# A change to a kernel

A Trainium2 kernel in Tile for eight cores. Each change is traced through the code before it is run; then its result is given, and at the end why.

## The inputs

From the reference program:

~~~python
kernel_name = 'mk_conv_preact_d2_conv_nhwc16_8150a6'
_drawn_inputs = setup_float32
def setup_float32(seed: int = 0):
    np.random.seed(seed)
    _w = jnp.asarray
    def _rec_inputs():
        import jax
        import jax.numpy as jnp
        _gk = jax.random.key(0)
        x = -7.109e-05 + 0.9999 * jax.random.normal(jax.random.fold_in(_gk, 1), (64, 256, 256, 16), jnp.float32)
        return x
    x = _rec_inputs()
    def _L0_conv_setup():
        import jax, jax.numpy as jnp
        import numpy as np
        from jax import lax
        N, H, W, C = (64, 256, 256, 16)
        O, K = (16, 3)
        key = jax.random.key(0)
        k_in, k_u, k_v, k_w = jax.random.split(key, 4)
        u = jax.random.normal(k_u, (O, K), dtype=jnp.float32) * np.sqrt(2.0 / (O + K)).astype(np.float32)
        v = jax.random.normal(k_v, (O, K), dtype=jnp.float32) * np.sqrt(2.0 / (O + K)).astype(np.float32)
        w = jax.random.normal(k_w, (O, C), dtype=jnp.float32) * np.sqrt(2.0 / (O + C)).astype(np.float32)
        b = jnp.zeros((O,), dtype=jnp.float32)
        inputs = jax.random.normal(k_in, (N, H, W, C), dtype=jnp.float32)
        return {'inputs': inputs, 'u': u, 'v': v, 'w': w, 'b': b}
    _L0_conv_all = _L0_conv_setup()
    _L0_conv_in = {k: v for k, v in _L0_conv_all.items() if k in ('u', 'v', 'w', 'b', )}
    del _L0_conv_all
    def _L1_conv_setup():
        import jax, jax.numpy as jnp
        import numpy as np
        from jax import lax
        N, H, W, C = (64, 256, 256, 16)
        O, K = (16, 3)
        key = jax.random.key(0)
        k_in, k_u, k_v, k_w = jax.random.split(key, 4)
        u = jax.random.normal(k_u, (O, K), dtype=jnp.float32) * np.sqrt(2.0 / (O + K)).astype(np.float32)
        v = jax.random.normal(k_v, (O, K), dtype=jnp.float32) * np.sqrt(2.0 / (O + K)).astype(np.float32)
        w = jax.random.normal(k_w, (O, C), dtype=jnp.float32) * np.sqrt(2.0 / (O + C)).astype(np.float32)
        b = jnp.zeros((O,), dtype=jnp.float32)
        inputs = jax.random.normal(k_in, (N, H, W, C), dtype=jnp.float32)
        return {'inputs': inputs, 'u': u, 'v': v, 'w': w, 'b': b}
    _L1_conv_all = _L1_conv_setup()
    _L1_conv_in = {k: v for k, v in _L1_conv_all.items() if k in ('u', 'v', 'w', 'b', )}
    del _L1_conv_all
    return {
        "x": x,
        "L0_conv_u": _L0_conv_in["u"],
        "L0_conv_v": _L0_conv_in["v"],
        "L0_conv_w": _L0_conv_in["w"],
        "L0_conv_b": _L0_conv_in["b"],
        "L1_conv_u": _L1_conv_in["u"],
        "L1_conv_v": _L1_conv_in["v"],
        "L1_conv_w": _L1_conv_in["w"],
        "L1_conv_b": _L1_conv_in["b"],
    }
def setup_float32(seed=0):
    import zlib
    import numpy as np
    out = dict(_drawn_inputs(seed))
    spreads = {'L0_conv_b': (0.0, 0.1), 'L1_conv_b': (0.0, 0.1)}
    factors = {}
    for name, (base, spread) in spreads.items():
        noise = np.random.default_rng([zlib.crc32(name.encode()), seed]).standard_normal(out[name].shape)
        drawn = base * np.exp(spread * noise) if base else spread * noise
        out[name] = jnp.asarray(drawn.astype(out[name].dtype))
    for name, factor in factors.items():
        out[name] = (out[name] * factor).astype(out[name].dtype)
    return out
def setup_inputs():
    return {k: jnp.asarray(v).astype(jnp.bfloat16) for k, v in setup_float32(0).items()}
~~~

## The kernel

This version passes the check below.

~~~python
from contextlib import ExitStack
import numpy as np
from concourse import mybir, bass
from concourse.libnrt import PhysicalAddress, get_dma_mask_from_physical, logical_to_physical_core_id
F32 = mybir.dt.float32
BF = mybir.dt.bfloat16
ALU = mybir.AluOpType
ACTF = mybir.ActivationFunctionType
POOL = mybir.EngineType.Pool
PERIODS = 9
def input_shard_spec():
    return {}
def _tables():
    p = np.arange(128)
    r, wi, c = p // 64, (p // 16) % 4, p % 16
    mc = (c[:, None] == np.arange(16)[None]).astype(np.float32)
    wo = np.arange(6) - 1
    mu = np.zeros((128, 3, 6), np.float32)
    for j in range(3):
        mu[:, j, :] = (wi[:, None] - wo[None] + 1) == j
    mv = np.zeros((128, 3, 3), np.float32)
    for i in range(3):
        for ro in range(2):
            mv[:, i, ro] = (r - ro + 1) == i
        mv[:, i, 2] = np.where(r == 0, i == 2, i == 0)
    mg = np.zeros((128, 2, 32), np.float32)
    for g in range(8):
        mg[:, :, g * 4 : g * 4 + 4] = ((c // 2) == g)[:, None, None]
    ident = np.eye(128, dtype=np.float32)
    return np.concatenate([a.reshape(128, -1) for a in (mc, mu, mv, mg, ident)], axis=1)
def kernel(tc, ins, outs):
    nc = tc.nc
    x, out = ins["x"], outs[0]
    ov = out[:].rearrange("n (p r) w c -> n p r (w c)", r=2)
    pid = nc.sync.partition_id()
    tab = _tables()
    tabd = nc.inline_tensor(tab, name="tables")
    groups = [list(range(8))]
    def image(k, r):
        if k < 4:
            return 8 * k + r
        if k < 8:
            return 31 + 7 * (k - 4) + r if r else None
        return {1: 61, 2: 62, 3: 63, 4: 60}.get(r)
    def image_index(k):
        if k < 4:
            return pid + 8 * k
        if k < 8:
            return pid + (31 + 7 * (k - 4))
        return (pid & 3) + 60
    with (
        tc.sbuf_pool(name="const", bufs=1) as const,
        tc.sbuf_pool(name="xp", bufs=1) as xp,
        tc.sbuf_pool(name="op", bufs=4) as op,
        tc.sbuf_pool(name="sm", bufs=2) as sm,
        tc.psum_pool(name="ptp", bufs=2) as ptp,
        tc.psum_pool(name="pcv", bufs=3) as pcv,
        ExitStack() as late,
    ):
        setup_pool = tc.sbuf_pool(name="setup", bufs=1)
        su = setup_pool.__enter__()
        nc.scalar.preload_act_table(ACTF.Sqrt)
        X = {}
        XB = [xp.tile([128, 2, 4096], BF, name=f"x{i}") for i in range(4)]
        def load(k, parts):
            X[k] = XB[k % 4]
            src = x[bass.ds(image_index(k), 1)].rearrange("n (p r) w c -> (n p) r (w c)", r=2)
            def go():
                n = 4096 // parts
                for h in range(parts):
                    nc.sync.dma_start(out=X[k][:, :, h * n : (h + 1) * n], in_=src[:, :, h * n : (h + 1) * n])
            if k < 4:
                go()
            else:
                with tc.If(pid > 0):
                    go()
        load(0, 4)
        T = su.tile([128, tab.shape[1]], F32, name="T")
        nc.scalar.dma_start(out=T[:], in_=tabd[:])
        us = su.tile([128, 2, 16, 3], BF, name="us")
        vs = su.tile([128, 2, 16, 3], BF, name="vs")
        ws = su.tile([128, 2, 16, 16], BF, name="ws")
        bs = su.tile([128, 2, 16], BF, name="bs")
        for L in range(2):
            for t, nm in ((us, "u"), (vs, "v"), (ws, "w")):
                src = ins[f"L{L}_conv_{nm}"][:, :].flatten().rearrange("(o f) -> o f", o=1)
                nc.scalar.dma_start(out=t[:, L].rearrange("p a b -> p (a b)"), in_=src.broadcast_to([128, src.shape[1]]))
            src = ins[f"L{L}_conv_b"][:].rearrange("(o f) -> o f", o=1)
            nc.scalar.dma_start(out=bs[:, L], in_=src.broadcast_to([128, 16]))
        for k in range(1, 4):
            load(k, 2)
        o = 0
        mc = T[:, o : o + 16]
        o += 16
        mu = T[:, o : o + 18].rearrange("p (j w) -> p j w", j=3)
        o += 18
        mv = T[:, o : o + 9].rearrange("p (i r) -> p i r", i=3)
        o += 9
        mgt = const.tile([128, 2, 32], F32, name="mgt")
        mg = mgt[:]
        nc.gpsimd.tensor_copy(out=mg, in_=T[:, o : o + 64].rearrange("p (s g) -> p s g", s=2))
        o += 64
        ident = const.tile([128, 128], BF, name="ident")
        nc.gpsimd.tensor_copy(out=ident[:], in_=T[:, o : o + 128])
        ones = const.tile([128, 128], BF, name="ones")
        nc.gpsimd.memset(ones[:], 1.0 / 128)
        onesf = const.tile([128, 128], F32, name="onesf")
        nc.gpsimd.memset(onesf[:], 1.0 / 512)
        epst = const.tile([128, 1], F32, name="epst")
        nc.gpsimd.memset(epst[:], 1e-5)
        sts = [const.tile([128, 2, 8, 4], F32, name=f"st{i}") for i in range(2)]
        for t in sts:
            nc.gpsimd.memset(t[:], 0.0)
        junk = const.tile([128, 2, 128, 2], BF, name="junk")
        XTs = [const.tile([128, 64, 132], BF, name=f"xt{i}") for i in range(2)]
        for xt in XTs:
            nc.gpsimd.memset(xt[:, :, 1:2], 0.0)
            nc.gpsimd.memset(xt[:, :, 130:131], 0.0)
        Ws, brow = [], []
        for L in range(2):
            wm = su.tile([128, 16, 16], F32, name="wm")
            nc.gpsimd.tensor_tensor(out=wm[:], in0=ws[:, L], in1=mc.unsqueeze(1).broadcast_to([128, 16, 16]), op=ALU.mult)
            A = su.tile([128, 16], F32, name="A")
            nc.vector.tensor_reduce(out=A[:], in_=wm[:], op=ALU.add, axis=mybir.AxisListType.X)
            U = su.tile([128, 6, 16], F32, name="U")
            V = su.tile([128, 3, 16], F32, name="V")
            for dst, m, src, n in ((U, mu, us, 6), (V, mv, vs, 3)):
                for j in range(3):
                    a = m[:, j, :].unsqueeze(2).broadcast_to([128, n, 16])
                    b = src[:, L, :, j].unsqueeze(1).broadcast_to([128, n, 16])
                    if j == 0:
                        nc.gpsimd.tensor_tensor(out=dst[:], in0=a, in1=b, op=ALU.mult)
                    else:
                        t = su.tile([128, 6, 16], F32, name="tmpw")
                        nc.gpsimd.tensor_tensor(out=t[:, :n], in0=a, in1=b, op=ALU.mult)
                        nc.gpsimd.tensor_tensor(out=dst[:], in0=dst[:], in1=t[:, :n], op=ALU.add)
            nc.gpsimd.tensor_tensor(out=V[:], in0=V[:], in1=A[:].unsqueeze(1).broadcast_to([128, 3, 16]), op=ALU.mult)
            W = const.tile([128, 3, 6, 16], BF, name=f"W{L}")
            for rr in range(3):
                nc.gpsimd.tensor_tensor(out=W[:, rr], in0=U[:], in1=V[:, rr].unsqueeze(1).broadcast_to([128, 6, 16]), op=ALU.mult)
            br = const.tile([128, 32, 16], BF, name=f"br{L}")
            nc.gpsimd.tensor_copy(out=br[:], in_=bs[:, L].unsqueeze(1).broadcast_to([128, 32, 16]))
            Ws.append(W)
            brow.append(br)
        setup_pool.__exit__(None, None, None)
        slp = late.enter_context(tc.sbuf_pool(name="sl", bufs=3, reuse_waits="tile"))
        NACT = 4
        def stat_ops(bn, st, xt, half, nact):
            v = xt[:].rearrange("p r (w c) -> p r w c", c=16)
            def one(g):
                src = v[:, :, half * 128 : (half + 1) * 128, 2 * g : 2 * g + 2]
                if g < 8 - nact:
                    nc.vector.bn_stats(out=bn[:, g, half, :], in_=src)
                else:
                    nc.scalar.activation(out=junk[:], in_=src, func=ACTF.Identity, scale=1.0 / 256, accum_out=st[:, 0, g, half : half + 1])
                    nc.scalar.activation(out=junk[:], in_=src, func=ACTF.Square, scale=1.0 / 16, accum_out=st[:, 1, g, half : half + 1])
            order = [g for p in zip(range(8 - nact), range(8 - nact, 8)) for g in p] if nact == 4 else list(range(8))
            return [lambda g=g: one(g) for g in order]
        def finish_stats(bn, st, nact):
            n = 8 - nact
            t = bn[:, :n].rearrange("p g h (e s) -> p (g h e) s", s=3)
            s0 = st[:, 0, :n].rearrange("p g k -> p (g k)")
            s1 = st[:, 1, :n].rearrange("p g k -> p (g k)")
            nc.vector.tensor_copy(out=s0, in_=t[:, :, 1])
            sq = sm.tile([128, 32], F32, name="sq")
            nc.vector.tensor_tensor(out=sq[:, : 4 * n], in0=t[:, :, 1], in1=t[:, :, 1], op=ALU.mult)
            nc.vector.scalar_tensor_tensor(out=s1, in0=t[:, :, 2], scalar=1.0 / 256, in1=sq[:, : 4 * n], op0=ALU.mult, op1=ALU.add)
            ps = ptp.tile([128, 2, 32], F32, name="pstat", tag="tp")
            nc.tensor.matmul(ps[:].rearrange("p a b -> p (a b)"), lhsT=onesf[:], rhs=st[:].rearrange("p a g b -> p (a g b)"), start=True, stop=True)
            pr = sm.tile([128, 2, 32], F32, name="pr")
            nc.vector.tensor_tensor(out=pr[:], in0=ps[:], in1=mg, op=ALU.mult)
            me = sm.tile([128, 2], F32, name="me")
            nc.vector.tensor_reduce(out=me[:], in_=pr[:], op=ALU.add, axis=mybir.AxisListType.X)
            var = sm.tile([128, 1], F32, name="var")
            nc.vector.scalar_tensor_tensor(out=var[:], in0=me[:, 0:1], scalar=me[:, 0:1], in1=me[:, 1:2], op0=ALU.mult, op1=ALU.subtract)
            nc.vector.tensor_scalar(out=var[:], in0=var[:], scalar1=-1.0, scalar2=0.0, op0=ALU.mult, op1=ALU.max)
            sd = sm.tile([128, 1], F32, name="sd")
            nc.scalar.activation(out=sd[:], in_=var[:], func=ACTF.Sqrt, bias=epst[:])
            rs = sm.tile([128, 1], F32, name="rs")
            nc.vector.reciprocal(out=rs[:], in_=sd[:])
            nb = sm.tile([128, 1], F32, name="nb")
            nc.vector.scalar_tensor_tensor(out=nb[:], in0=me[:, 0:1], scalar=-1.0, in1=rs[:], op0=ALU.mult, op1=ALU.mult)
            return rs, nb
        def transposes(i, xt, XT, rs, nb):
            tp = ptp.tile([128, 8, 128], BF, name="tp")
            for b in range(8):
                for r in range(2):
                    nc.tensor.transpose(out=tp[64 * r : 64 * r + 64, b], in_=xt[:, r, (8 * i + b) * 64 : (8 * i + b + 1) * 64], identity=ident[:])
            nc.scalar.activation(out=XT[:, 8 * i : 8 * i + 8, 2:130], in_=tp[:], func=ACTF.Identity, scale=rs[:], bias=nb[:])
        def conv(L, g, XT):
            ps = pcv.tile([128, 2, 512], F32, name="cps")
            W = Ws[L]
            for ro in range(2):
                nc.tensor.matmul(ps[:, ro], lhsT=ones[:], rhs=brow[L][:].rearrange("p a b -> p (a b)"), start=True, stop=False, skip_group_check=True)
            jobs = []
            for bi in range(-1, 9):
                b = 8 * g + bi
                if not 0 <= b < 64:
                    continue
                a, z = max(-1, -4 * bi), min(4, 31 - 4 * bi)
                jobs.append((b, (4 * bi + a) * 16, (4 * bi + z + 1) * 16, a + 1, z + 2))
            for b, c0, c1, a, z in jobs:
                for ro in range(2):
                    nc.tensor.matmul(ps[:, ro, c0:c1], lhsT=XT[:, b, 2:130], rhs=W[:, ro, a:z].rearrange("p a b -> p (a b)"), start=False, stop=False, skip_group_check=True)
            for n, (b, c0, c1, a, z) in enumerate(jobs):
                last = n == len(jobs) - 1
                nc.tensor.matmul(ps[:, 0, c0:c1], lhsT=XT[64:128, b, 1:129], rhs=W[64:128, 2, a:z].rearrange("p a b -> p (a b)"), start=False, stop=last, skip_group_check=True)
                nc.tensor.matmul(ps[:, 1, c0:c1], lhsT=XT[0:64, b, 3:131], rhs=W[0:64, 2, a:z].rearrange("p a b -> p (a b)"), start=False, stop=last, skip_group_check=True)
            return ps
        def gather(k, q, oc):
            senders = [r for r in range(1, 8) if image(k, r) is not None]
            slot = slp.tile([128, 7, 2, 1024], BF, name="slot")
            with tc.collective(replica_groups=groups, sems=1, shared_outs=[slot[:]], alternate_barrier_sems=True) as cc:
                for arm in tc.SwitchCoreId([POOL]):
                    rank = arm.logical % 8
                    base = arm.logical - rank
                    phys = [logical_to_physical_core_id(base + r, arm.node_id_4, trn_type="TRN2") for r in range(8)]
                    me = arm.pa.phys
                    if rank in senders:
                        pa = PhysicalAddress.from_phys(phys[0], node_id=arm.node_id_4)
                        cc.remote_dma(
                            slot[:, rank - 1],
                            oc[:],
                            remote_sem=cc.sems[0],
                            pid=pa.pnc,
                            routing_id=pa.rid,
                            dma_engine_mask=get_dma_mask_from_physical(me, phys[0]),
                        )
                    else:
                        cc.wait_entry_barrier(synchronizes=[slot[:]])
                        if rank == 0:
                            tot = sum(bin(get_dma_mask_from_physical(phys[r], me)).count("1") for r in senders)
                            cc.wait_inc(cc.sems[0], tot, acquire=[slot[:]])
            with tc.If(pid == 0):
                if image(k, 0) is not None:
                    nc.sync.dma_start(out=ov[image(k, 0), :, :, q * 1024 : (q + 1) * 1024], in_=oc[:])
                for r in senders:
                    nc.sync.dma_start(out=ov[image(k, r), :, :, q * 1024 : (q + 1) * 1024], in_=slot[:, r - 1])
        BN = {}
        def bnt(key):
            BN[key] = sm.tile([128, 8, 2, 6], F32, name=f"bn{key[1]}")
            return BN[key]
        def layer(L, k):
            XT = XTs[L]
            nact = NACT if L == 0 else 0
            norm = {}
            oc = {}
            def first():
                norm["s"] = finish_stats(BN.pop((k, L)), sts[L], nact)
                if L == 0:
                    bnt((k, 1))
                transposes(0, X[k], XT, *norm["s"])
            def step(g):
                if g < 7:
                    transposes(g + 1, X[k], XT, *norm["s"])
                ps = conv(L, g, XT)
                sl = slice(g * 512, (g + 1) * 512)
                if L == 0:
                    nc.vector.scalar_tensor_tensor(out=X[k][:, :, sl], in0=ps[:], scalar=0.0, in1=X[k][:, :, sl], op0=ALU.max, op1=ALU.add)
                    if g in (3, 7):
                        for f in stat_ops(BN[k, 1], sts[1], X[k], g // 4, 0):
                            f()
                else:
                    if g % 2 == 0:
                        oc["t"] = op.tile([128, 2, 1024], BF, name="oc")
                    o = oc["t"]
                    nc.vector.scalar_tensor_tensor(out=o[:, :, (g % 2) * 512 : (g % 2 + 1) * 512], in0=ps[:], scalar=0.0, in1=X[k][:, :, sl], op0=ALU.max, op1=ALU.add)
                    if g % 2 == 1:
                        gather(k, g // 2, o)
            return [first] + [lambda g=g: step(g) for g in range(8)]
        def stats0(k):
            bnt((k, 0))
            return stat_ops(BN[k, 0], sts[0], X[k], 0, NACT) + stat_ops(BN[k, 0], sts[0], X[k], 1, NACT)
        for f in stats0(0):
            f()
        for f in layer(0, 0):
            f()
        for f in stats0(1):
            f()
        for k in range(PERIODS):
            if 1 <= k and k + 3 < PERIODS:
                load(k + 3, 2)
            b = layer(1, k)
            a = layer(0, k + 1) if k + 1 < PERIODS else []
            s0 = stats0(k + 2) if k + 2 < PERIODS else []
            for i in range(max(len(a), len(b) + 1)):
                if i < len(a):
                    a[i]()
                if 1 <= i <= len(b):
                    b[i - 1]()
                for f in s0[2 * i : 2 * i + 2]:
                    f()
~~~

## The check

Each version is built for the chip and then run in the instruction-level simulator with its race detector on. The run must end, and the outputs must be finite and agree with the reference within bounds. A version can fail by a data race, a semaphore race, a deadlock, NaN or inf, wrong values, a read of memory that it has not written, or a refusal by the build. The simulator fills memory that was never written with NaN and refuses most reads of bytes that still belong to an earlier tile. Tile gives a tile its slot at its first write; tiles of one tag take their slots in the order in which the code first writes them, while other ready work may be reordered; a deadlock over slots is found when the kernel is built.

## Change 1, to the kernel above

~~~diff
--- before.py
+++ after.py
@@ -23,9 +23,9 @@
         for ro in range(2):
             mv[:, i, ro] = (r - ro + 1) == i
         mv[:, i, 2] = np.where(r == 0, i == 2, i == 0)
-    mg = np.zeros((128, 2, 32), np.float32)
+    mg = np.zeros((128, 2, 64), np.float32)
     for g in range(8):
-        mg[:, :, g * 4 : g * 4 + 4] = ((c // 2) == g)[:, None, None]
+        mg[:, :, g * 8 : g * 8 + 8] = ((c // 2) == g)[:, None, None]
     ident = np.eye(128, dtype=np.float32)
     return np.concatenate([a.reshape(128, -1) for a in (mc, mu, mv, mg, ident)], axis=1)
 def kernel(tc, ins, outs):
@@ -96,21 +96,18 @@
         o += 18
         mv = T[:, o : o + 9].rearrange("p (i r) -> p i r", i=3)
         o += 9
-        mgt = const.tile([128, 2, 32], F32, name="mgt")
+        mgt = const.tile([128, 2, 64], F32, name="mgt")
         mg = mgt[:]
-        nc.gpsimd.tensor_copy(out=mg, in_=T[:, o : o + 64].rearrange("p (s g) -> p s g", s=2))
-        o += 64
+        nc.gpsimd.tensor_copy(out=mg, in_=T[:, o : o + 128].rearrange("p (s g) -> p s g", s=2))
+        o += 128
         ident = const.tile([128, 128], BF, name="ident")
         nc.gpsimd.tensor_copy(out=ident[:], in_=T[:, o : o + 128])
         ones = const.tile([128, 128], BF, name="ones")
-        nc.gpsimd.memset(ones[:], 1.0 / 128)
+        nc.gpsimd.memset(ones[:], 1.0 / 64)
         onesf = const.tile([128, 128], F32, name="onesf")
         nc.gpsimd.memset(onesf[:], 1.0 / 512)
         epst = const.tile([128, 1], F32, name="epst")
         nc.gpsimd.memset(epst[:], 1e-5)
-        sts = [const.tile([128, 2, 8, 4], F32, name=f"st{i}") for i in range(2)]
-        for t in sts:
-            nc.gpsimd.memset(t[:], 0.0)
         junk = const.tile([128, 2, 128, 2], BF, name="junk")
         XTs = [const.tile([128, 64, 132], BF, name=f"xt{i}") for i in range(2)]
         for xt in XTs:
@@ -138,79 +135,110 @@
             W = const.tile([128, 3, 6, 16], BF, name=f"W{L}")
             for rr in range(3):
                 nc.gpsimd.tensor_tensor(out=W[:, rr], in0=U[:], in1=V[:, rr].unsqueeze(1).broadcast_to([128, 6, 16]), op=ALU.mult)
-            br = const.tile([128, 32, 16], BF, name=f"br{L}")
-            nc.gpsimd.tensor_copy(out=br[:], in_=bs[:, L].unsqueeze(1).broadcast_to([128, 32, 16]))
+            br = const.tile([128, 16], BF, name=f"br{L}")
+            nc.gpsimd.tensor_copy(out=br[:], in_=bs[:, L])
             Ws.append(W)
             brow.append(br)
         setup_pool.__exit__(None, None, None)
-        slp = late.enter_context(tc.sbuf_pool(name="sl", bufs=3, reuse_waits="tile"))
-        NACT = 4
-        def stat_ops(bn, st, xt, half, nact):
-            v = xt[:].rearrange("p r (w c) -> p r w c", c=16)
-            def one(g):
-                src = v[:, :, half * 128 : (half + 1) * 128, 2 * g : 2 * g + 2]
-                if g < 8 - nact:
-                    nc.vector.bn_stats(out=bn[:, g, half, :], in_=src)
-                else:
-                    nc.scalar.activation(out=junk[:], in_=src, func=ACTF.Identity, scale=1.0 / 256, accum_out=st[:, 0, g, half : half + 1])
-                    nc.scalar.activation(out=junk[:], in_=src, func=ACTF.Square, scale=1.0 / 16, accum_out=st[:, 1, g, half : half + 1])
-            order = [g for p in zip(range(8 - nact), range(8 - nact, 8)) for g in p] if nact == 4 else list(range(8))
-            return [lambda g=g: one(g) for g in order]
-        def finish_stats(bn, st, nact):
-            n = 8 - nact
-            t = bn[:, :n].rearrange("p g h (e s) -> p (g h e) s", s=3)
-            s0 = st[:, 0, :n].rearrange("p g k -> p (g k)")
-            s1 = st[:, 1, :n].rearrange("p g k -> p (g k)")
-            nc.vector.tensor_copy(out=s0, in_=t[:, :, 1])
-            sq = sm.tile([128, 32], F32, name="sq")
-            nc.vector.tensor_tensor(out=sq[:, : 4 * n], in0=t[:, :, 1], in1=t[:, :, 1], op=ALU.mult)
-            nc.vector.scalar_tensor_tensor(out=s1, in0=t[:, :, 2], scalar=1.0 / 256, in1=sq[:, : 4 * n], op0=ALU.mult, op1=ALU.add)
-            ps = ptp.tile([128, 2, 32], F32, name="pstat", tag="tp")
-            nc.tensor.matmul(ps[:].rearrange("p a b -> p (a b)"), lhsT=onesf[:], rhs=st[:].rearrange("p a g b -> p (a g b)"), start=True, stop=True)
-            pr = sm.tile([128, 2, 32], F32, name="pr")
-            nc.vector.tensor_tensor(out=pr[:], in0=ps[:], in1=mg, op=ALU.mult)
-            me = sm.tile([128, 2], F32, name="me")
-            nc.vector.tensor_reduce(out=me[:], in_=pr[:], op=ALU.add, axis=mybir.AxisListType.X)
-            var = sm.tile([128, 1], F32, name="var")
-            nc.vector.scalar_tensor_tensor(out=var[:], in0=me[:, 0:1], scalar=me[:, 0:1], in1=me[:, 1:2], op0=ALU.mult, op1=ALU.subtract)
-            nc.vector.tensor_scalar(out=var[:], in0=var[:], scalar1=-1.0, scalar2=0.0, op0=ALU.mult, op1=ALU.max)
-            sd = sm.tile([128, 1], F32, name="sd")
-            nc.scalar.activation(out=sd[:], in_=var[:], func=ACTF.Sqrt, bias=epst[:])
-            rs = sm.tile([128, 1], F32, name="rs")
-            nc.vector.reciprocal(out=rs[:], in_=sd[:])
-            nb = sm.tile([128, 1], F32, name="nb")
-            nc.vector.scalar_tensor_tensor(out=nb[:], in0=me[:, 0:1], scalar=-1.0, in1=rs[:], op0=ALU.mult, op1=ALU.mult)
-            return rs, nb
-        def transposes(i, xt, XT, rs, nb):
+        nearp = late.enter_context(tc.sbuf_pool(name="near", bufs=3, reuse_waits="tile"))
+        farp = late.enter_context(tc.sbuf_pool(name="far", bufs=3, reuse_waits="tile"))
+        class Stats:
+            def __init__(self, L, k, parts, nact):
+                self.xt, self.parts, self.nact, self.n = X[k], parts, nact, 8 - nact
+                self.e = 512 // parts
+                self.bn = sm.tile([128, 8, parts, 6], F32, name=f"bn{L}")
+                self.st = sm.tile([128, 2, 8, 2 * parts], F32, name=f"st{L}")
+                if nact:
+                    nc.gpsimd.memset(self.st[:, :, self.n :], 0.0)
+            def src(self, g, part):
+                w = 256 // self.parts
+                v = self.xt[:].rearrange("p r (w c) -> p r w c", c=16)
+                return v[:, :, part * w : (part + 1) * w, 2 * g : 2 * g + 2]
+            def dve(self, part):
+                return [lambda g=g: nc.vector.bn_stats(out=self.bn[:, g, part, :], in_=self.src(g, part)) for g in range(self.n)]
+            def act(self, part):
+                def one(g, f, i):
+                    c = 256.0 * 2 / self.parts
+                    w = 256 // self.parts
+                    nc.scalar.activation(
+                        out=junk[:, :, :w], in_=self.src(g, part), func=f, scale=1.0 / c if i == 0 else 1.0 / c**0.5,
+                        accum_out=self.st[:, i, g, part : part + 1],
+                    )
+                return [lambda g=g, i=i, f=f: one(g, f, i) for g in range(self.n, 8) for i, f in enumerate((ACTF.Identity, ACTF.Square))]
+            def p1(self):
+                n, m = self.n, self.n * 2 * self.parts
+                t = self.bn[:, :n].rearrange("p g h (e s) -> p (g h e) s", s=3)
+                s0 = self.st[:, 0, :n].rearrange("p g k -> p (g k)")
+                s1 = self.st[:, 1, :n].rearrange("p g k -> p (g k)")
+                nc.vector.tensor_copy(out=s0, in_=t[:, :, 1])
+                sq = sm.tile([128, 64], F32, name="sq")
+                nc.vector.tensor_tensor(out=sq[:, :m], in0=t[:, :, 1], in1=t[:, :, 1], op=ALU.mult)
+                nc.vector.scalar_tensor_tensor(out=s1, in0=t[:, :, 2], scalar=self.parts / 512.0, in1=sq[:, :m], op0=ALU.mult, op1=ALU.add)
+            def mm(self):
+                w = 16 * self.parts
+                self.ps = ptp.tile([128, 2, 64], F32, name="pstat", tag="tp")
+                rhs = self.st[:].rearrange("p a g b -> p (a g b)")
+                nc.tensor.matmul(self.ps[:].rearrange("p a b -> p (a b)")[:, : 2 * w], lhsT=onesf[:], rhs=rhs, start=True, stop=True)
+            def p2(self):
+                q = self.parts
+                pr = sm.tile([128, 2, 8, q * 2], F32, name=f"pr{q}")
+                psv = self.ps[:].rearrange("p a b -> p (a b)")[:, : 32 * q].rearrange("p (a g b) -> p a g b", a=2, g=8)
+                msk = mg.rearrange("p a (g b) -> p a g b", b=8)[:, :, :, : 2 * q]
+                self.me = sm.tile([128, 2], F32, name="me")
+                nc.vector.scalar_tensor_tensor(out=pr[:], in0=psv, scalar=2.0 / q, in1=msk, op0=ALU.mult, op1=ALU.mult)
+                nc.vector.tensor_reduce(out=self.me[:], in_=pr[:].rearrange("p a g b -> p a (g b)"), op=ALU.add, axis=mybir.AxisListType.X)
+                var = sm.tile([128, 1], F32, name="var")
+                me = self.me
+                nc.vector.scalar_tensor_tensor(out=var[:], in0=me[:, 0:1], scalar=me[:, 0:1], in1=me[:, 1:2], op0=ALU.mult, op1=ALU.subtract)
+                nc.vector.tensor_scalar(out=var[:], in0=var[:], scalar1=-1.0, scalar2=0.0, op0=ALU.mult, op1=ALU.max)
+                self.sd = sm.tile([128, 1], F32, name="sd")
+                nc.scalar.activation(out=self.sd[:], in_=var[:], func=ACTF.Sqrt, bias=epst[:])
+            def p3(self):
+                self.rs = sm.tile([128, 1], F32, name="rs")
+                nc.vector.reciprocal(out=self.rs[:], in_=self.sd[:])
+                self.nb = sm.tile([128, 1], F32, name="nb")
+                nc.vector.scalar_tensor_tensor(out=self.nb[:], in0=self.me[:, 0:1], scalar=-1.0, in1=self.rs[:], op0=ALU.mult, op1=ALU.mult)
+        ST = {}
+        def transposes(k, i):
             tp = ptp.tile([128, 8, 128], BF, name="tp")
             for b in range(8):
                 for r in range(2):
-                    nc.tensor.transpose(out=tp[64 * r : 64 * r + 64, b], in_=xt[:, r, (8 * i + b) * 64 : (8 * i + b + 1) * 64], identity=ident[:])
-            nc.scalar.activation(out=XT[:, 8 * i : 8 * i + 8, 2:130], in_=tp[:], func=ACTF.Identity, scale=rs[:], bias=nb[:])
-        def conv(L, g, XT):
-            ps = pcv.tile([128, 2, 512], F32, name="cps")
-            W = Ws[L]
-            for ro in range(2):
-                nc.tensor.matmul(ps[:, ro], lhsT=ones[:], rhs=brow[L][:].rearrange("p a b -> p (a b)"), start=True, stop=False, skip_group_check=True)
-            jobs = []
+                    nc.tensor.transpose(out=tp[64 * r : 64 * r + 64, b], in_=X[k][:, r, (8 * i + b) * 64 : (8 * i + b + 1) * 64], identity=ident[:])
+            return tp
+        def evacuate(L, k, i, tp):
+            s = ST[L, k]
+            nc.scalar.activation(out=XTs[L][:, 8 * i : 8 * i + 8, 2:130], in_=tp[:], func=ACTF.Identity, scale=s.rs[:], bias=s.nb[:])
+        def blocks(g):
             for bi in range(-1, 9):
                 b = 8 * g + bi
-                if not 0 <= b < 64:
-                    continue
-                a, z = max(-1, -4 * bi), min(4, 31 - 4 * bi)
-                jobs.append((b, (4 * bi + a) * 16, (4 * bi + z + 1) * 16, a + 1, z + 2))
-            for b, c0, c1, a, z in jobs:
+                if 0 <= b < 64:
+                    a, z = max(-1, -4 * bi), min(4, 31 - 4 * bi)
+                    yield b, (4 * bi + a) * 16, (4 * bi + z + 1) * 16, a + 1, z + 2
+        def conv_halves(L, g, ps):
+            W, XT = Ws[L], XTs[L]
+            br = brow[L][:].unsqueeze(1).broadcast_to([128, 32, 16])
+            nc.tensor.matmul(ps[:, 0], lhsT=ones[64:128, :], rhs=br[64:128], start=True, stop=False, skip_group_check=True)
+            nc.tensor.matmul(ps[:, 1], lhsT=ones[0:64, :], rhs=br[0:64], start=True, stop=False, skip_group_check=True)
+            for b, c0, c1, a, z in blocks(g):
+                nc.tensor.matmul(ps[:, 0, c0:c1], lhsT=XT[64:128, b, 1:129], rhs=W[64:128, 2, a:z].rearrange("p a b -> p (a b)"), start=False, stop=False, skip_group_check=True)
+                nc.tensor.matmul(ps[:, 1, c0:c1], lhsT=XT[0:64, b, 3:131], rhs=W[0:64, 2, a:z].rearrange("p a b -> p (a b)"), start=False, stop=False, skip_group_check=True)
+        def conv_main(L, g, ps):
+            W, XT = Ws[L], XTs[L]
+            jobs = list(blocks(g))
+            for n, (b, c0, c1, a, z) in enumerate(jobs):
                 for ro in range(2):
-                    nc.tensor.matmul(ps[:, ro, c0:c1], lhsT=XT[:, b, 2:130], rhs=W[:, ro, a:z].rearrange("p a b -> p (a b)"), start=False, stop=False, skip_group_check=True)
-            for n, (b, c0, c1, a, z) in enumerate(jobs):
-                last = n == len(jobs) - 1
-                nc.tensor.matmul(ps[:, 0, c0:c1], lhsT=XT[64:128, b, 1:129], rhs=W[64:128, 2, a:z].rearrange("p a b -> p (a b)"), start=False, stop=last, skip_group_check=True)
-                nc.tensor.matmul(ps[:, 1, c0:c1], lhsT=XT[0:64, b, 3:131], rhs=W[0:64, 2, a:z].rearrange("p a b -> p (a b)"), start=False, stop=last, skip_group_check=True)
-            return ps
+                    nc.tensor.matmul(ps[:, ro, c0:c1], lhsT=XT[:, b, 2:130], rhs=W[:, ro, a:z].rearrange("p a b -> p (a b)"), start=False, stop=n == len(jobs) - 1, skip_group_check=True)
+        def finish_layer(L, k, g, ps, oc):
+            sl = slice(g * 512, (g + 1) * 512)
+            o = X[k][:, :, sl] if L == 0 else oc[:, :, (g % 2) * 512 : (g % 2 + 1) * 512]
+            nc.vector.scalar_tensor_tensor(out=o, in0=ps[:], scalar=0.0, in1=X[k][:, :, sl], op0=ALU.max, op1=ALU.add)
+        turn = [0]
         def gather(k, q, oc):
             senders = [r for r in range(1, 8) if image(k, r) is not None]
-            slot = slp.tile([128, 7, 2, 1024], BF, name="slot")
-            with tc.collective(replica_groups=groups, sems=1, shared_outs=[slot[:]], alternate_barrier_sems=True) as cc:
+            halves = [[r for r in senders if r < 4], [r for r in senders if r >= 4]]
+            slots = [nearp.tile([128, 3, 2, 1024], BF, name="near"), farp.tile([128, 4, 2, 1024], BF, name="far")]
+            turn[0] += 1
+            with tc.collective(replica_groups=groups, sems=2, shared_outs=[s[:] for s in slots], stream=f"s{turn[0] % 3}") as cc:
                 for arm in tc.SwitchCoreId([POOL]):
                     rank = arm.logical % 8
                     base = arm.logical - rank
@@ -218,75 +246,135 @@
                     me = arm.pa.phys
                     if rank in senders:
                         pa = PhysicalAddress.from_phys(phys[0], node_id=arm.node_id_4)
+                        h = rank // 4
                         cc.remote_dma(
-                            slot[:, rank - 1],
+                            slots[h][:, rank - (1 if h == 0 else 4)],
                             oc[:],
-                            remote_sem=cc.sems[0],
+                            remote_sem=cc.sems[h],
                             pid=pa.pnc,
                             routing_id=pa.rid,
                             dma_engine_mask=get_dma_mask_from_physical(me, phys[0]),
                         )
                     else:
-                        cc.wait_entry_barrier(synchronizes=[slot[:]])
+                        cc.wait_entry_barrier(synchronizes=[s[:] for s in slots])
                         if rank == 0:
-                            tot = sum(bin(get_dma_mask_from_physical(phys[r], me)).count("1") for r in senders)
-                            cc.wait_inc(cc.sems[0], tot, acquire=[slot[:]])
+                            for h in range(2):
+                                if halves[h]:
+                                    tot = sum(bin(get_dma_mask_from_physical(phys[r], me)).count("1") for r in halves[h])
+                                    cc.wait_inc(cc.sems[h], tot, acquire=[slots[h][:]])
+            def store(r, src):
+                nc.sync.dma_start(out=ov[image(k, r), :, :, q * 1024 : (q + 1) * 1024], in_=src)
             with tc.If(pid == 0):
                 if image(k, 0) is not None:
-                    nc.sync.dma_start(out=ov[image(k, 0), :, :, q * 1024 : (q + 1) * 1024], in_=oc[:])
+                    store(0, oc[:])
                 for r in senders:
-                    nc.sync.dma_start(out=ov[image(k, r), :, :, q * 1024 : (q + 1) * 1024], in_=slot[:, r - 1])
-        BN = {}
-        def bnt(key):
-            BN[key] = sm.tile([128, 8, 2, 6], F32, name=f"bn{key[1]}")
-            return BN[key]
-        def layer(L, k):
-            XT = XTs[L]
-            nact = NACT if L == 0 else 0
-            norm = {}
-            oc = {}
-            def first():
-                norm["s"] = finish_stats(BN.pop((k, L)), sts[L], nact)
-                if L == 0:
-                    bnt((k, 1))
-                transposes(0, X[k], XT, *norm["s"])
-            def step(g):
-                if g < 7:
-                    transposes(g + 1, X[k], XT, *norm["s"])
-                ps = conv(L, g, XT)
-                sl = slice(g * 512, (g + 1) * 512)
-                if L == 0:
-                    nc.vector.scalar_tensor_tensor(out=X[k][:, :, sl], in0=ps[:], scalar=0.0, in1=X[k][:, :, sl], op0=ALU.max, op1=ALU.add)
-                    if g in (3, 7):
-                        for f in stat_ops(BN[k, 1], sts[1], X[k], g // 4, 0):
-                            f()
-                else:
-                    if g % 2 == 0:
+                    store(r, slots[r // 4][:, r - (1 if r < 4 else 4)])
+        def slots():
+            A = [(0, k, g) for k in range(PERIODS) for g in range(8)]
+            B = [(1, k, g) for k in range(PERIODS) for g in range(8)]
+            seq = [(a, None) for a in A[:8]]
+            seq += [(None, b) for b in B[:2]]
+            seq += list(zip(A[8:14], B[2:8]))
+            seq += [(a, None) for a in A[14:19]]
+            rest = len(A) - 19
+            seq += list(zip(A[19:], B[8 : 8 + rest]))
+            seq += [(None, b) for b in B[8 + rest :]]
+            return seq
+        seq = slots()
+        where = {j: t for t, pair in enumerate(seq) for j in pair if j}
+        following = {}
+        for L in range(2):
+            line = sorted((j for j in where if j[0] == L), key=lambda j: j[1:])
+            following.update(zip(line, line[1:]))
+        first_evac = {}
+        for t, pair in enumerate(seq):
+            for L, k, g in filter(None, pair):
+                if g == 0:
+                    prev = where.get((L, k - 1, 7))
+                    first_evac[L, k] = t - 1
+        pend_dve, pend_act = [], []
+        def push(L, k, part):
+            s = ST[L, k]
+            d = first_evac[L, k]
+            pend_dve.extend((d, f) for f in s.dve(part))
+            pend_act.extend((d, f) for f in s.act(part))
+        def take(pend, t, n):
+            pend.sort(key=lambda x: x[0])
+            got = []
+            while pend and (len(got) < n or pend[0][0] <= t):
+                got.append(pend.pop(0)[1])
+            return got
+        def new_stats0(k):
+            if k < PERIODS:
+                ST[0, k] = Stats(0, k, 2, 4 if k else 3)
+                for part in range(2):
+                    push(0, k, part)
+        order = {mybir.EngineType.PE, mybir.EngineType.DVE, mybir.EngineType.Activation}
+        with tc.manual_schedule(engines=order):
+            tps, psums, oc = {}, {}, {}
+            s = ST[0, 0] = Stats(0, 0, 2, 3)
+            for part in range(2):
+                for f in s.dve(part):
+                    f()
+                for f in s.act(part):
+                    f()
+            s.p1()
+            s.mm()
+            s.p2()
+            s.p3()
+            tps[0, 0, 0] = transposes(0, 0)
+            evacuate(0, 0, 0, tps.pop((0, 0, 0)))
+            new_stats0(1)
+            loaded = 4
+            for t, pair in enumerate(seq):
+                now = [j for j in pair if j]
+                nxt = []
+                for L in range(2):
+                    cand = [j for j in (seq[t + 1] if t + 1 < len(seq) else ()) if j and j[0] == L and j[2] == 0]
+                    mine = [j for j in now if j[0] == L]
+                    if mine and mine[0][2] < 7:
+                        nxt.append(following[mine[0]])
+                    elif cand:
+                        nxt.append(cand[0])
+                starts = [j for j in nxt if j[2] == 0]
+                for j in starts:
+                    for f in take(pend_dve, t, 0):
+                        f()
+                    for f in take(pend_act, t, 0):
+                        f()
+                    ST[j[:2]].p1()
+                for j in nxt:
+                    tps[j] = transposes(j[1], j[2])
+                for j in starts:
+                    ST[j[:2]].mm()
+                    ST[j[:2]].p2()
+                    ST[j[:2]].p3()
+                for j in nxt:
+                    evacuate(*j, tps.pop(j))
+                for L, k, g in now:
+                    psums[L] = pcv.tile([128, 2, 512], F32, name="cps")
+                    conv_halves(L, g, psums[L])
+                for L, k, g in now:
+                    conv_main(L, g, psums[L])
+                two = len(now) == 2
+                for f in take(pend_dve, t, 3 if two else 2):
+                    f()
+                for f in take(pend_act, t, 3 if two else 2):
+                    f()
+                for L, k, g in now:
+                    if L == 1 and g % 2 == 0:
                         oc["t"] = op.tile([128, 2, 1024], BF, name="oc")
-                    o = oc["t"]
-                    nc.vector.scalar_tensor_tensor(out=o[:, :, (g % 2) * 512 : (g % 2 + 1) * 512], in0=ps[:], scalar=0.0, in1=X[k][:, :, sl], op0=ALU.max, op1=ALU.add)
-                    if g % 2 == 1:
-                        gather(k, g // 2, o)
-            return [first] + [lambda g=g: step(g) for g in range(8)]
-        def stats0(k):
-            bnt((k, 0))
-            return stat_ops(BN[k, 0], sts[0], X[k], 0, NACT) + stat_ops(BN[k, 0], sts[0], X[k], 1, NACT)
-        for f in stats0(0):
-            f()
-        for f in layer(0, 0):
-            f()
-        for f in stats0(1):
-            f()
-        for k in range(PERIODS):
-            if 1 <= k and k + 3 < PERIODS:
-                load(k + 3, 2)
-            b = layer(1, k)
-            a = layer(0, k + 1) if k + 1 < PERIODS else []
-            s0 = stats0(k + 2) if k + 2 < PERIODS else []
-            for i in range(max(len(a), len(b) + 1)):
-                if i < len(a):
-                    a[i]()
-                if 1 <= i <= len(b):
-                    b[i - 1]()
-                for f in s0[2 * i : 2 * i + 2]:
-                    f()
+                    finish_layer(L, k, g, psums[L], oc.get("t"))
+                    if L == 0:
+                        parts = 4 if k == 0 else 2
+                        if (1, k) not in ST:
+                            ST[1, k] = Stats(1, k, parts, 2 if k == 0 else 0)
+                        if (g + 1) % (8 // parts) == 0:
+                            push(1, k, g * parts // 8)
+                        if g == 0:
+                            new_stats0(k + 1) if k else None
+                    else:
+                        if g % 2 == 1:
+                            gather(k, g // 2, oc["t"])
+                        if g == 7 and k + 4 < PERIODS:
+                            load(k + 4, 2)
~~~

### Trace

1. The hunks in order.
   - `_tables`: mask `mg` goes from 32 to 64 columns per half; the `T` offsets follow.
   - Constants: `mgt` is [128, 2, 64], `ones` is 1/64, and the shared `sts` tiles with their memsets are gone.
   - Bias: `br` shrinks to [128, 16].
   - Pools: `slp` becomes `nearp` and `farp`, 3 buffers each.
   - Statistics: class `Stats`, with `bn`, `st`, `sq`, `pr`, `me`, `sd`, `rs`, `nb` in `sm` (bufs 2) and `pstat` in `ptp`, tag `tp`.
   - Transposes and evacuation are split; conv is split into halves (now opening the group) and main.
   - `gather`: two slot tiles, two semaphores, streams `s0` to `s2`.
   - Driver: `seq`, deadlines, pending lists, and `tc.manual_schedule` over PE, DVE and Activation.

2. Tables. 16 + 18 + 9 = 43 columns precede the mask, which holds 2·64 = 128, and `ident` follows at 171 with 128 columns. The reads `T[:, o : o + 128]` twice, with `o += 128` between, match. Group g now has 8 columns, and `p2` takes the first `2 * q` of each 8: 4 for q = 2, 8 for q = 4. Closed.

3. Bias and halves. `lhsT=ones[64:128, :]` contracts 64 rows of 1/64, so the sum is b. The operand `br[64:128]` is a step-0 repeat of 16 values, 512 columns in all, legal as an SBUF read pattern. `cps` is two banks; bank 0 takes row half 64..127 and bank 1 takes 0..63, so during the halves no two row tiles share a bank. The Trainium skill's PSUM page says `first_mm` clears a bank's bits in the quadrants written and that different row tiles must not write one bank at once. The opening matmul covers all 128 partitions and 512 columns of its own bank. Closed.

4. Scaling of the statistics. For q = 2, `bn_stats` sees 512 elements, 256 in each even or odd part; `2.0 / q` is 1 and `onesf` is 1/512. For q = 4 each part has 128, `self.parts / 512.0` is 1/128, and the factor 0.5 corrects for twice the entries. The ACT scale is 1/256 or 1/128, likewise matched. Closed.

5. Space, in bytes per partition after setup. `xp` 65,536, `op` 16,384, `near` 36,864 and `far` 49,152 give 167,936. `const`: 512 + 256 + 256 + 512 + 32 + 1,024 + 33,792 + 1,152 + 64 = 37,600. `sm` per buffer: `bn0` 384, `bn1` 768, `st0` 256, `st1` 512, `sq` 256, `pr2` 256, `pr4` 512, and five small tiles at about 32 each, 3,104; doubled, 6,208. The total is 211,744 against about 208 KiB. It fits, by about 1.2 KB. PSUM: 2 banks of `tp` plus 3·2 of `cps` = 8, exactly full.

6. First slots of `seq`. t = 0..7 hold A (0,0,0)..(0,0,7); t = 8, 9 hold B (1,0,0), (1,0,1); t = 10 pairs (0,1,0) with (1,0,2); t = 15 pairs (0,1,5) with (1,0,7); t = 16..20 hold A only; t = 21 pairs (0,2,3) with (1,1,0).
   At t = 0, `nxt` is [(0,0,1)]: one `tp` tile, transposed and evacuated before the conv. `evacuate` needs `rs` of `ST[0, 0]`, computed before the loop. Closed.

7. t = 7: does the layer-1 start have its statistics? `now` is (0,0,7) and the next pair holds (1,0,0), so `nxt` is [(1,0,0)] and it is a start. `ST[j[:2]].p1()` is called there. The writers of `bn` part 3 come from `push(1, k, g * parts // 8)` with g = 7, parts = 4, after `finish_layer` later in the same trip. So `p1` for (1,0) reads `bn[:, :6]` with part 3 unwritten: parts 0, 1, 2 were pushed at g = 1, 3, 5, and the `take(pend_dve, t, 0)` before `p1` flushes only what is due. The `sm` slot is the first of its tag, so those bytes would be NaN. This is a real fault, if the kernel reaches the simulator.

8. `tp` slots at that same start. At t = 7 one transpose tile is held, and `pstat` takes the second slot. `p2` reads it, `p3` follows, then `evacuate` frees the first. Two slots suffice; no cycle at t = 7.

9. t = 9: does the first start with two entries in `nxt` also fit in two slots? `now` is [(1,0,1)]. For L = 0, `mine` is empty and `cand` is (0,1,0), which is appended. For L = 1, `mine[0][2]` is 1, so (1,0,2) is appended. `nxt` is [(0,1,0), (1,0,2)] and `starts` is [(0,1,0)].
   The code then writes, in order: `tps[j] = transposes(j[1], j[2])` for both, giving two `tp` tiles; then `ST[j[:2]].mm()`, whose `ptp.tile([128, 2, 64], F32, name="pstat", tag="tp")` is a third tile of the same tag. `ptp` still has `bufs=2`. The earlier tile, (1,0,1), was already evacuated at t = 8, so exactly both slots are held.

10. Who could free a slot for `pstat`?
    - The tile of (0,1,0) is freed by `evacuate(0, 1, 0, ...)`, which reads `s.rs` and `s.nb` of `ST[0, 1]`. Those come from `p3`, which needs `self.sd`, the Sqrt in `p2`, which needs `self.me`, which reads `self.ps`, the `pstat` tile itself. That is a pure data cycle.
    - The tile of (1,0,2) is freed by its own evacuation, with statistics from `ST[1, 0]` that do not need this `pstat`. Could it go first? Under `tc.manual_schedule(engines=order)`, Activation is one of the engines held to the written order. In that order the Sqrt of `p2` comes first, then `evacuate(0,1,0)`, then `evacuate(1,0,2)`. The Sqrt waits for `pstat`, so this release lies behind it on the same queue.
    Neither slot can be freed before `pstat` is written.

11. Is it the same elsewhere? At t = 20, `now` is (0,2,2), and `nxt` is [(0,2,3), (1,1,0)] with (1,1,0) the start. Both slots are again held, and the evacuation of (0,2,3) is written after the Sqrt. The pattern recurs at later starts while both layers run. The version before wrote `finish_stats` before `transposes(0, ...)`, so its `pstat` never waited on the tile it was to normalise.

12. Remaining places, briefly. In `gather`, ranks 1..3 fill `slots[0]` at rank - 1 and ranks 4..7 fill `slots[1]` at rank - 4; rank 0 waits per half, and the stores use the same indices. For k = 8 the senders 1..4 leave one rank in the far half. Semaphore details of `stream=` are not in the printed lines. `load(k + 4, 2)` at g = 7 of layer 1 refills `XB[k % 4]` after the last read of image k is written.

13. Weighing. Two faults stand. The unwritten `bn` part at t = 7 would show only when the simulator executes `p1`. The slot cycle at t = 9 holds on every schedule that keeps the written Activation order, and a slot deadlock is found while the kernel is built, before any simulation. The forecast is therefore a deadlock over the two `tp` slots, with NaN or an unwritten read as the next candidate.

Verdict before the run: it deadlocks (chance of passing: 3 in 100).

### Result

The version deadlocked.

~~~text
concourse.bass_interp.DeadlockException: Deadlock detected!
Tile st0_4605 (needed by I-4606, InstMemset from kernel.py::152) is waiting for a slot of tag 'st0' (without tag= or offset=, a tile's tag is its name) of pool 'sm' (bufs=2); all of that tag's slots are held by st0_1800, st0_289.
Tile pstat_962 (needed by I-963, InstMatmult from kernel.py::181) is waiting for a slot of tag 'tp' of pool 'ptp' (bufs=2); all of that tag's slots are held by tp_928, tp_945.
If the tiles on a line above must be live at the same time, raise bufs= for their tag or give some of them another tag.
Core 0, ins I-966, InstTensorScalarPtr from kernel.py::188 deadlocked waiting for instruction I-963, InstMatmult from kernel.py::181 to complete in instruction I-966
Core 0, ins I-967, InstTensorReduce from kernel.py::189 deadlocked waiting for instruction I-966, InstTensorScalarPtr from kernel.py::188 to complete in instruction I-967
Core 0, ins I-969, InstTensorScalarPtr from kernel.py::192 deadlocked waiting for instruction I-967, InstTensorReduce from kernel.py::189 to complete in instruction I-969
Core 0, ins I-970, InstTensorScalarPtr from kernel.py::193 deadlocked waiting for instruction I-969, InstTensorScalarPtr from kernel.py::192 to complete in instruction I-970
Core 0, ins I-972, InstActivation from kernel.py::195 deadlocked waiting for instruction I-970, InstTensorScalarPtr from kernel.py::193 to complete in instruction I-972
Core 0, ins I-974, InstReciprocal from kernel.py::198 deadlocked waiting for instruction I-972, InstActivation from kernel.py::195 to complete in instruction I-974
Core 0, ins I-974, InstReciprocal from kernel.py::198 deadlocked waiting for instruction I-970, InstTensorScalarPtr from kernel.py::193 to start in instruction I-974
Core 0, ins I-976, InstTensorScalarPtr from kernel.py::200 deadlocked waiting for instruction I-974, InstReciprocal from kernel.py::198 to complete in instruction I-976
[cut]
~~~

## Trying a fix

Steps 9 and 10 found it: pstat_962, first written by I-963, needs a tag 'tp' slot held by tp_928 and tp_945, and Sqrt I-972 waits behind it. The st0_4605 line is likely a consequence. The `mm` must precede the transposes; step 7's missing `bn` part needs an empty slot.

~~~diff
--- before.py
+++ after.py
@@ -274,4 +274,5 @@
             B = [(1, k, g) for k in range(PERIODS) for g in range(8)]
             seq = [(a, None) for a in A[:8]]
+            seq += [(None, None)]
             seq += [(None, b) for b in B[:2]]
             seq += list(zip(A[8:14], B[2:8]))
@@ -344,10 +345,10 @@
                         f()
                     ST[j[:2]].p1()
-                for j in nxt:
-                    tps[j] = transposes(j[1], j[2])
                 for j in starts:
                     ST[j[:2]].mm()
                     ST[j[:2]].p2()
                     ST[j[:2]].p3()
+                for j in nxt:
+                    tps[j] = transposes(j[1], j[2])
                 for j in nxt:
                     evacuate(*j, tps.pop(j))
~~~

Each `pstat` now finds earlier `tp` tiles already evacuated in written order, and `p2` frees it for the second transpose tile. The empty trip t = 8 moves the start of (1,0,0) behind the push of part 3, whose deadline becomes 8, so `p1` reads written bytes. Memory totals are unchanged. The remaining risk is the new collective streams and their semaphores, which no run has reached; it keeps the chance moderate. Chance of passing: 62 in 100.

The patched version failed with a semaphore race.

~~~text
concourse.bass_interp.WorkerRaceCondition: Worker process crashed during simulation: 1 (exit code 1), 2 (exit code 1), 4 (exit code 1)
Worker 1 raised bass_rust.SemaphoreRace: core 7 (I-3745) increments semaphore 255:monotonic_255 from 16 to 18 and is ordered neither after Pool (I-1033)'s wait for it >= 16 nor after core 0 (I-1026) (incremented it to 2), core 1 (I-1026) (incremented it to 4), core 7 (I-1026) (incremented it to 6), core 5 (I-1026) (incremented it to 8), core 3 (I-1026) (incremented it to 10), core 2 (I-1026) (incremented it to 12), core 6 (I-1026) (incremented it to 14), core 4 (I-1026) (incremented it to 16), which that wait counted: on hardware it may land first and be what that wait saw instead.
(The other workers' errors are in this exception's `raised`, and on stderr.)
~~~

### A second try, on top of the first

The first try's faults no longer show: the build passes, and a third fault appears. Core 7's I-3745 raises monotonic_255 from 16 to 18. The counted I-1026 increments are eight times 2, one per core, which fits the entry barrier of an early `gather`. I-3745 is likely a later gather's ready signal on the same semaphore; `turn[0] % 3` returns to a stream every fourth gather. Nothing orders it after Pool's wait I-1033 or after the increments counted there, so it could stand in for a missing one. The change replaced `alternate_barrier_sems=True` by `stream=` on that line. A repair must put another barrier between two uses of one semaphore. The former single alternating sequence does so, and passed; both slot halves and both data semaphores stay. Stream assignment itself is not printed.

~~~diff
--- before.py
+++ after.py
@@ -233,11 +233,9 @@
             o = X[k][:, :, sl] if L == 0 else oc[:, :, (g % 2) * 512 : (g % 2 + 1) * 512]
             nc.vector.scalar_tensor_tensor(out=o, in0=ps[:], scalar=0.0, in1=X[k][:, :, sl], op0=ALU.max, op1=ALU.add)
-        turn = [0]
         def gather(k, q, oc):
             senders = [r for r in range(1, 8) if image(k, r) is not None]
             halves = [[r for r in senders if r < 4], [r for r in senders if r >= 4]]
             slots = [nearp.tile([128, 3, 2, 1024], BF, name="near"), farp.tile([128, 4, 2, 1024], BF, name="far")]
-            turn[0] += 1
-            with tc.collective(replica_groups=groups, sems=2, shared_outs=[s[:] for s in slots], stream=f"s{turn[0] % 3}") as cc:
+            with tc.collective(replica_groups=groups, sems=2, shared_outs=[s[:] for s in slots], alternate_barrier_sems=True) as cc:
                 for arm in tc.SwitchCoreId([POOL]):
                     rank = arm.logical % 8
~~~

With one sequence of gathers and alternating barrier semaphores, a signal reuses a semaphore only after the barrier between has completed, and every core joined that one after its earlier wait. Slot counts, SBUF and PSUM totals stay as they were. What is new is two data semaphores and two shared outputs under alternation, and the numeric results and later reuse of the slots have not been reached; these leave a moderate doubt. Chance of passing: 72 in 100.

The patched version passed the check.

The check confirms the three changes together; they were not run on a chip, and no run tested the empty trip alone. The last two runs differ only in the option of the collective and its `turn` counter, so that edit is what removed the race. The patch cures the faults but likely adds more order than needed, giving up the rotation of streams. "every fourth gather" is false: `turn[0] % 3` repeats every third, as at turns 1 and 4. The match of ids to gathers, and of streams to semaphores, was a guess at lines not printed, and so was the account of how the alternating option reuses its semaphores. "A repair must put another barrier" is too strict: any order of the later signal after the wait, or after the increments that the wait counted, would do. Nor must `mm` precede both transposes: it is enough that `pstat` is written before the second `tp` tile.

## Why change 1 failed

Two rules decide the case. The slot count comes from `bufs=2`, and tiles of one tag take the slots in the written order of their first writes: a tile must find a slot before others of its tag take both, unless the release of one of them does not depend on it and is not written behind its consumers on an ordered engine. The earlier kernel was protected because `finish_stats` stood before `transposes(0, ...)`.

The second rule is for a wait for at least a count: another core's increment that it does not count must be ordered after the wait, or after the increments that it counts. The run after the first try showed an increment ordered after neither. The earlier kernel had `alternate_barrier_sems=True`, which likely put another barrier between two uses of one semaphore.

On a chip. The build stops while the instructions are being ordered, so no program exists and nothing reaches a chip.

The trace in hindsight. The forecast was right. Steps 9 and 10 decided it: two `tp` tiles written before `pstat`, and the only independent release queued behind the Sqrt on Activation. The result settles the slot cycle; that it falls at t = 9 is likely, since the message prints ids and no trip number. Step 7's second fault stands in the code, but no run showed it, because the first try mended it together with the cycle. The patched version keeps the empty trip, so that part 3 is pushed before the start. Step 12 left the `stream=` semaphores open, and there the run after the first try found a race that neither step 13 nor the verdict had listed.

To carry over. When a reschedule hoists tile writes ahead of a small tile that shares their tag, count the live tiles at each trip. Then check that one release does not depend on the small tile and is not written behind its consumers on an ordered engine. When a change also drops an option that alternates barrier semaphores, ask what now orders the next signal after the earlier wait.
